# A change to a kernel

A Trainium2 kernel in Tile for eight cores. Each change is traced through the code before it is run; then its result is given, and at the end why.

## The inputs

From the reference program:

~~~python
kernel_name = 'mk_prb_d1_jaxref_r4_d49618'
~~~

The reference program's inputs, by name, type and shape, before any split over the cores:

~~~text
L0_attn_x: bfloat16 [8, 1024, 256]
L0_attn_W_in: bfloat16 [256, 512]
L0_attn_b_in: bfloat16 [512]
L0_attn_conv_w: bfloat16 [256, 1, 4]
L0_attn_conv_b: bfloat16 [256]
L0_attn_W_bc: bfloat16 [256, 32]
L0_attn_b_bc: bfloat16 [32]
L0_attn_W_dt: bfloat16 [256, 256]
L0_attn_b_dt: bfloat16 [256]
L0_attn_A_log: bfloat16 [256, 16]
L0_attn_D: bfloat16 [256]
L0_attn_W_out: bfloat16 [256, 256]
L0_attn_b_out: bfloat16 [256]
L0_attn_ln_g: bfloat16 [256]
L0_attn_ln_b: bfloat16 [256]
L0_ffn_gate_w: bfloat16 [256, 8]
L0_ffn_w1: bfloat16 [8, 256, 512]
L0_ffn_b1: bfloat16 [8, 512]
L0_ffn_ln1_g: bfloat16 [8, 512]
L0_ffn_ln1_b: bfloat16 [8, 512]
L0_ffn_w2: bfloat16 [8, 512, 256]
L0_ffn_b2: bfloat16 [8, 256]
L0_ffn_ln_g: bfloat16 [256]
L0_ffn_ln_b: bfloat16 [256]
~~~

## The kernel

This version passes the check below. Parts that the changes do not touch are left out, as marked.

~~~python
from concourse import bass, mybir
from concourse.masks import make_identity
BF = mybir.dt.bfloat16
F32 = mybir.dt.float32
I32 = mybir.dt.int32
U32 = mybir.dt.uint32
ALU = mybir.AluOpType
ACT = mybir.ActivationFunctionType
AX = mybir.AxisListType
ENG = mybir.EngineType
EPS = 1e-5
NT = 8
NS = 23
BATCHES = [list(range(0, 6)), list(range(6, 12)), list(range(12, 18)), list(range(18, 23))]
# ... lines 15 to 20 left out
def kernel(tc, ins, outs):
    nc = tc.nc
    V, S, G, T = nc.vector, nc.scalar, nc.gpsimd, nc.tensor
    dma = nc.sync.dma_start
    i_ = lambda n: ins["L0_" + n]
    with (
        tc.sbuf_pool(name="const", bufs=1) as cp,
        tc.sbuf_pool(name="work", bufs=1) as wp,
        tc.psum_pool(name="psum", bufs=1) as pp,
        tc.tile_pool(name="dram", bufs=1, space=bass.MemoryType.DRAM) as dp,
        tc.manual_schedule(engines={ENG.Activation, ENG.PE, ENG.DVE, ENG.Pool}),
    ):
        def pm(shape, dt, name):
            return pp.tile(shape, dt, name=name, bufs=4, tag="m")
        ident = cp.tile([128, 128], BF, name="ident")
        make_identity(nc, ident[:])
        eps_c = cp.tile([128, 1], F32, name="eps_c")
        V.memset(eps_c[:], EPS)
        ones = cp.tile([128, 128], BF, name="ones")
        V.memset(ones[:], 1.0)
        x_sb = cp.tile([128, NT, 256], BF, name="x_sb", tag="x_sb")
        xv = i_("attn_x")[0].rearrange("(k p) d -> p k d", p=128)
        w_in = cp.tile([128, 2, 512], BF, name="w_in")
        dma(out=x_sb[:, 0:2, :], in_=xv[:, 0:2, :])
        dma(out=x_sb[:, 2:4, :], in_=xv[:, 2:4, :])
# ... lines 46 to 75 stand in the diff
        ys_d = dp.tile([NS * 128, 256], BF, name="ys_d")
        dma(out=xs_d[:, :].rearrange("(j p) d -> p j d", p=128), in_=zt[:].unsqueeze(1).to_broadcast([128, NS, 256]))
        b1e = cp.tile([8, 512], BF, name="b1e")
# ... lines 79 to 86 stand in the diff
        V.memset(b_outr[:], 0.0)
        cwf = cp.tile([128, 2, 4], F32, name="cwf")
        G.tensor_copy(cwf[:], cw[:])
        dconv = cp.tile([128, 2, 4, 128], BF, name="dconv")
        for h in range(2):
            for j in range(4):
                G.tensor_scalar(dconv[:, h, j, :], ident[:], cwf[:, h, j:j + 1], None, op0=ALU.mult)
        cvf = cp.tile([128, 10], F32, name="cvf")
        G.tensor_copy(cvf[:], cv[:])
        b_in, conv_b, b_dt, dvec = cvf[:, 0:4], cvf[:, 4:6], cvf[:, 6:8], cvf[:, 8:10]
        b_bccf = cp.tile([16, 1], F32, name="b_bccf")
        G.tensor_copy(b_bccf[:], b_bcc[:])
        xs = cp.tile([128, 2, 1027], BF, name="xs", tag="xs")
        V.memset(xs[:, :, 0:3], 0.0)
        mhalf = cp.tile([128, 8], F32, name="mhalf")
        V.memset(mhalf[:], -0.5)
        mv = cp.tile([128, NT, 2], F32, name="mv")
# ... lines 104 to 113 stand in the diff
            V.reciprocal(rstd0[:, c * 4:c * 4 + 4], rstd0[:, c * 4:c * 4 + 4])
            for k in range(c * 4, c * 4 + 4):
                V.tensor_scalar(xn[:, k, :], x_sb[:, k, :], mv[:, k, 0:1], rstd0[:, k:k + 1], op0=ALU.subtract, op1=ALU.mult)
        def x_trans(c, kp, act):
            pt = pm([128, 2, 2, 128], BF, "pt")
            for kk in range(2):
                k = c * 4 + kp * 2 + kk
                for h in range(2):
                    T.transpose(pt[:, h, kk, :], xn[:, k, h * 128:(h + 1) * 128], ident[:])
            k0 = c * 4 + kp * 2
            o, p = xnT[:, :, k0 * 128:(k0 + 2) * 128], pt[:].rearrange("p h k t -> p h (k t)")
            S.activation(o, p, ACT.Identity) if act else V.tensor_copy(o, p)
# ... lines 126 to 130 left out
        uT = cp.tile([128, NT, 256], BF, name="uT")
        btok = cp.tile([128, NT, 16], F32, name="btok")
        cT = cp.tile([16, 1024], BF, name="cT")
        c_d = dp.tile([16, 1024], BF, name="c_d")
        cbc = {}
        def in_proj(c, o):
            p = pm([128, 512], F32, "pin")
            for k in range(2):
                T.matmul(p[:], w_in[:, k, o * 128:(o + 1) * 128], xnT[:, k, CS[c]], start=k == 0, stop=k == 1)
            return p
        def ssm_in(c, h, act):
            p = in_proj(c, h)
            o = xs[:, h, 3 + c * 512:3 + (c + 1) * 512]
            if act:
                S.activation(o, p[:], ACT.Identity, bias=b_in[:, h:h + 1])
            else:
                V.tensor_scalar(o, p[:], b_in[:, h:h + 1], None, op0=ALU.add)
        def conv(c, h):
            p = pm([128, 512], F32, "pcv")
            for j in range(4):
                T.matmul(p[:], dconv[:, h, j, :], xs[:, h, c * 512 + j:c * 512 + j + 512], start=j == 0, stop=j == 3)
            S.activation(xc[:, h, CS[c]], p[:], ACT.Silu, bias=conv_b[:, h:h + 1])
        def gate_in(c, o):
            p = in_proj(c, 2 + o)
            S.activation(gate[:, o, CS[c]], p[:], ACT.Silu, bias=b_in[:, 2 + o:3 + o])
        def c_proj(c, act):
            sl = CS[c]
            p = pm([128, 512], F32, "pct")
            for k in range(2):
                T.matmul(p[:16, :], w_bc[:, k, 16:32], xc[:, k, sl], start=k == 0, stop=k == 1)
            if act:
                S.activation(cT[:, sl], p[:16, :], ACT.Identity, bias=b_bccf[:, 0:1])
            else:
                V.tensor_scalar(cT[:, sl], p[:16, :], b_bccf[:, 0:1], None, op0=ALU.add)
            dma(out=c_d[:, sl], in_=cT[:, sl])
        def c_bcast(c, q):
            t = wp.tile([128, 4, 512], BF, name="cbc", bufs=4)
            dma(out=t[:], in_=c_d[q * 4:q * 4 + 4, CS[c]].partition_broadcast(128))
            cbc[c, q] = t
        def b_proj(c):
            pb = pm([128, 4, 16], F32, "pb")
            for k in range(4):
                tk = slice(c * 512 + k * 128, c * 512 + (k + 1) * 128)
                for kk in range(2):
                    T.matmul(pb[:, k, :], xc[:, kk, tk], w_bc[:, kk, 0:16], start=kk == 0, stop=False)
                T.matmul(pb[:, k, :], ones[:], b_bcr[:, 0:16], start=False, stop=True)
            V.tensor_copy(btok[:, c * 4:c * 4 + 4, :], pb[:])
        def dt_proj(c, h):
            sl = CS[c]
            p = pm([128, 512], F32, "pdt")
            for k in range(2):
                T.matmul(p[:], w_dt[:, k, h * 128:(h + 1) * 128], xc[:, k, sl], start=k == 0, stop=k == 1)
            S.activation(dt[:, h, sl], p[:], ACT.Softplus, bias=b_dt[:, h:h + 1])
        def u_mul(c, h):
            V.tensor_tensor(u[:, h, CS[c]], dt[:, h, CS[c]], xc[:, h, CS[c]], op=ALU.mult)
        def u_trans(c, kp, act):
            pt = pm([128, 2, 2, 128], BF, "ptu")
            for h in range(2):
                for kk in range(2):
                    k = c * 4 + kp * 2 + kk
                    T.transpose(pt[:, kk, h, :], u[:, h, k * 128:(k + 1) * 128], ident[:])
# ... lines 192 to 262 stand in the diff
            for e2 in e2s:
                V.memset(e2[:], 0.0)
                V.memset(e2[:, 0:1], 1.0)
        w_out = cp.tile([128, 2, 256], BF, name="w_out")
        def bcast(name, n):
            t = cp.tile([128, n], BF, name="bc_" + name)
            dma(out=t[:], in_=i_(name)[:].partition_broadcast(128))
            return t
        late = {}
        def late_loads():
            dma(out=b2e[:8, :], in_=i_("ffn_b2")[:, :])
            dma(out=brows[1:2], in_=i_("ffn_ln1_b")[:, :].unsqueeze(0))
            dma(out=w_out[:], in_=i_("attn_W_out")[:, :].rearrange("(k p) o -> p k o", p=128))
            dma(out=b_outr[0:1, :], in_=i_("attn_b_out")[:].unsqueeze(0))
            for n in ("attn_ln_g", "attn_ln_b", "ffn_ln_g", "ffn_ln_b"):
                late[n] = bcast(n, 256)
        def expert_biases():
            b1s = cp.tile([8, 2], F32, name="b1s")
            b2s = b1s
            V.tensor_reduce(b1s[:, 0:1], b1e[:], axis=AX.X, op=ALU.add)
            V.tensor_scalar(b1s[:, 0:1], b1s[:, 0:1], 1.0 / 512, None, op0=ALU.mult)
            V.tensor_scalar(b1e[:], b1e[:], b1s[:, 0:1], None, op0=ALU.subtract)
            V.tensor_reduce(b2s[:, 1:2], b2e[:8], axis=AX.X, op=ALU.add)
# ... lines 286 to 296 stand in the diff
            V.tensor_scalar(wos[:], wos[:], 1.0 / 256, None, op0=ALU.mult)
            for k in range(2):
                V.tensor_scalar(w_out[:, k, :], w_out[:, k, :], wos[:, k:k + 1], None, op0=ALU.subtract)
            bos = cp.tile([1, 1], F32, name="bos")
            V.tensor_reduce(bos[:], b_outr[0:1, :], axis=AX.X, op=ALU.add)
            V.tensor_scalar(bos[:], bos[:], 1.0 / 256, None, op0=ALU.mult)
            V.tensor_scalar(b_outr[0:1, :], b_outr[0:1, :], bos[:, 0:1], None, op0=ALU.subtract)
        xb = cp.tile([128, NT, 256], BF, name="xb")
        def residual():
            beb = cp.tile([128, 256], BF, name="beb")
            V.tensor_tensor(beb[:], late["attn_ln_b"][:], late["ffn_ln_b"][:], op=ALU.add)
            V.tensor_tensor(xb[:], x_sb[:], beb[:].unsqueeze(1).to_broadcast([128, NT, 256]), op=ALU.add)
        m8 = cp.tile([128, NT, 8], F32, name="m8")
        ix = cp.tile([128, NT, 8], U32, name="ix")
        ixf = cp.tile([128, NT, 2], F32, name="ixf")
        oh = cp.tile([128, NT * 2, 8], F32, name="oh")
        ohv = oh[:].rearrange("p (k s) e -> p k s e", s=2)
        mask = cp.tile([128, 9, 8], BF, name="mask")
        mf = mask[:].rearrange("p k e -> p (k e)")
        cum = cp.tile([128, 9, 8], F32, name="cum")
        pr = cp.tile([128, NT, 2, 8], F32, name="pr")
        pos = cp.tile([128, NT, 2], U32, name="pos")
        eti = cp.tile([1, NS], I32, name="eti")
        wts = cp.tile([128, NT, 2], F32, name="wts")
        combb = cp.tile([128, NT, 8], BF, name="combb")
        combT = cp.tile([128, NT, 128], BF, name="combT")
        def route_top():
# ... lines 324 to 329 stand in the diff
            V.tensor_tensor(oh[:], iota8[:].unsqueeze(1).to_broadcast([128, NT * 2, 8]), ixf[:].rearrange("p k s -> p (k s)").unsqueeze(2).to_broadcast([128, NT * 2, 8]), op=ALU.is_equal)
            V.tensor_tensor(mask[:, 0:8, :], ohv[:, :, 0, :], ohv[:, :, 1, :], op=ALU.add)
        def route_count():
            pc = pm([128, 9, 8], F32, "pc")
            pcf = pc[:].rearrange("p k e -> p (k e)")
            T.matmul(pcf, lst[:], mf, start=True, stop=False, skip_group_check=True)
            for s in range(1, 9):
                T.matmul(pcf[:, s * 8:72], ones[:], mf[:, 0:72 - s * 8], start=False, stop=s == 8, skip_group_check=True)
            V.tensor_copy(cum[:], pc[:])
        def route_pos():
            ti = cp.tile([128, 8], I32, name="ti")
            V.tensor_scalar(ti[:], cum[:, 8, :], 127.0, None, op0=ALU.add)
# ... lines 342 to 347 left out
            V.tensor_tensor_scan(tinc[:], one8[:], tf[:], 0.0, op0=ALU.mult, op1=ALU.add)
            base = cp.tile([128, 8], F32, name="base")
            V.tensor_tensor(base[:], tinc[:], tf[:], op=ALU.subtract)
            V.tensor_scalar(base[:], base[:], 128.0, None, op0=ALU.mult)
            V.tensor_tensor(cum[:, 0:8, :], cum[:, 0:8, :], base[:].unsqueeze(1).to_broadcast([128, 8, 8]), op=ALU.add)
            V.tensor_tensor(pr[:], ohv, cum[:, 0:8, :].unsqueeze(2).to_broadcast([128, 8, 2, 8]), op=ALU.mult)
            posf = cp.tile([128, NT, 2], F32, name="posf")
            V.tensor_reduce(posf[:], pr[:], axis=AX.X, op=ALU.add)
            V.tensor_copy(pos[:], posf[:])
            late["tinc"] = tinc
        def route_tiles():
            cmp = cp.tile([1, NS, 8], F32, name="cmp")
            V.tensor_tensor(cmp[:], late["tinc"][0:1, :].unsqueeze(1).to_broadcast([1, NS, 8]), iotas[:].unsqueeze(2).to_broadcast([1, NS, 8]), op=ALU.is_le)
            etf = cp.tile([1, NS], F32, name="etf")
            V.tensor_reduce(etf[:], cmp[:], axis=AX.X, op=ALU.add)
            V.tensor_scalar(eti[:], etf[:], 7.0, None, op0=ALU.min)
        def route_w1():
            V.tensor_tensor(wts[:, :, 1], m8[:, :, 1], m8[:, :, 0], op=ALU.subtract)
            S.activation(wts[:, :, 1], wts[:, :, 1], ACT.Exp)
        def route_w2():
            V.tensor_scalar(wts[:, :, 0], wts[:, :, 1], 1.0, None, op0=ALU.add)
            V.reciprocal(wts[:, :, 0], wts[:, :, 0])
            V.tensor_tensor(wts[:, :, 1], wts[:, :, 1], wts[:, :, 0], op=ALU.mult)
            V.tensor_tensor(pr[:], ohv, wts[:].unsqueeze(3).to_broadcast([128, NT, 2, 8]), op=ALU.mult)
            V.tensor_tensor(combb[:], pr[:, :, 0, :], pr[:, :, 1, :], op=ALU.add)
            V.memset(combT[:], 0.0)
        def route_comb():
            ptc = pm([128, NT, 128], BF, "ptc")
            for k in range(NT):
                T.transpose(ptc[:8, k, :], combb[:, k, :], ident[:])
            S.activation(combT[:8], ptc[:8], ACT.Identity)
        scat = []
        def scatter(k):
            for s in range(2):
                ii = G.indirect_dma_start(out=xs_d[:, :], out_offset=bass.IndirectOffsetOnAxis(ap=pos[:, k, s:s + 1], axis=0), in_=xn[:, k, :], in_offset=None)
                if scat:
                    tc.declare_no_dep(ii.ins, group="scat", reason="rows are distinct")
                tc.add_to_no_dep_group("scat", ii.ins)
                scat.append(ii)
# ... lines 387 to 397 stand in the diff
            if j == 0:
                state["ss", b] = wp.tile([128, 6], F32, name="ss", bufs=2)
            e = T.value_load(eti[0:1, i:i + 1], min_val=0, max_val=7)
            state["e", i] = e
            x = xg[b][:, j, :]
            pt = pm([128, 2, 128], BF, "pxt")
            for k in range(2):
                T.transpose(pt[:, k, :], x[:, k * 128:(k + 1) * 128], ident[:])
            xt = wp.tile([128, 2, 128], BF, name="xt", bufs=3)
            S.activation(xt[:], pt[:], ACT.Identity)
            state["xt", i] = xt
# ... lines 409 to 420 stand in the diff
            r = wp.tile([128, 6], F32, name="mr", bufs=2)
            G.tensor_scalar(t[:, :n], state["ss", b][:, :n], EPS, None, op0=ALU.add)
            G.tensor_tensor(r[:, :n], t[:, :n], mhalf[:, :n], op=ALU.pow)
            for j in range(n):
                G.tensor_tensor(e2s[j][:, 1:2], t[:, j:j + 1], r[:, j:j + 1], op=ALU.mult)
            state["r", b] = r
        def st_b(i):
            b, j = i // 6, i % 6
            dg = wp.tile([128, 128], BF, name="dg", bufs=2)
            V.tensor_scalar(dg[:], ident[:], state["r", b][:, j:j + 1], None, op0=ALU.mult)
            x = xg[b][:, j, :]
            px = pm([128, 3, 128], F32, "px")
            for k in range(2):
                T.matmul(px[:, k, :], x[:, k * 128:(k + 1) * 128], dg[:], start=True, stop=True)
            T.matmul(px[:, 2, :], e2s[j][:], dg[:], start=True, stop=True)
            xst = wp.tile([128, 3, 128], BF, name="xst", bufs=6)
            S.activation(xst[:], px[:], ACT.Identity)
            state["xst", i] = xst
        def st_c1(i):
            e, xst = state["e", i], state["xst", i]
            pt = pm([128, 4, 128], F32, "pmm")
# ... lines 442 to 448 stand in the diff
            state["gl", i] = gl
        def st_c2(i):
# ... lines 451 to 459 stand in the diff
            sq = wp.tile([128, 256], BF, name="sqn", bufs=2)
            ss = wp.tile([128, 1], F32, name="ssn", bufs=4)
            S.activation(sq[:], p[:], ACT.Square, scale=1.0 / 16, accum_out=ss[:])
            t = wp.tile([128, 1], F32, name="tn", bufs=4)
            r = wp.tile([128, 1], F32, name="rn", bufs=4)
            G.tensor_scalar(t[:], ss[:], EPS, None, op0=ALU.add)
            G.tensor_tensor(r[:], t[:], mhalf[:, 0:1], op=ALU.pow)
            return r
        def norm2(p, r, gb, k, out):
            o = wp.tile([128, 256], BF, name="o", bufs=2)
            V.scalar_tensor_tensor(o[:], p[:], r[:], gb[:], op0=ALU.mult, op1=ALU.mult)
            V.tensor_tensor(out[:, k, :], xb[:, k, :], o[:], op=ALU.add)
        def moe_get(k):
            yg_ = []
            for s in range(2):
                t = wp.tile([128, 256], BF, name="yge", bufs=6)
                G.indirect_dma_start(out=t[:], out_offset=None, in_=ys_d[:, :], in_offset=bass.IndirectOffsetOnAxis(ap=pos[:, k, s:s + 1], axis=0))
                yg_.append(t)
            state["yg", k] = yg_
        def moe_mm(k):
            p = pm([128, 256], F32, "pmo")
            T.matmul(p[:], combT[:, k, :], b2e[:], start=True, stop=False)
            T.matmul(p[:], ident[:], xn[:, k, :], start=False, stop=False)
            for s in range(2):
                dg = wp.tile([128, 128], BF, name="dgw", bufs=3)
                V.tensor_scalar(dg[:], ident[:], wts[:, k, s:s + 1], None, op0=ALU.mult)
                T.matmul(p[:], dg[:], state["yg", k][s][:], start=False, stop=s == 1)
            state["mo", k] = (p, norm1(p))
        def moe_fin(k, out):
            p, r = state["mo", k]
            norm2(p, r, late["ffn_ln_g"], k, out)
        def mam_mm(k):
            tk = slice(k * 128, (k + 1) * 128)
            p = pm([128, 256], F32, "pmo")
            for h in range(2):
                T.matmul(p[:], yg[:, h, tk], w_out[:, h, :], start=h == 0, stop=False)
            T.matmul(p[:], ones[:], b_outr[:], start=False, stop=False)
            T.matmul(p[:], ident[:], xn[:, k, :], start=False, stop=True)
            state["ma", k] = (p, norm1(p))
        def mam_fin(k, out):
            p, r = state["ma", k]
            norm2(p, r, late["attn_ln_g"], k, out)
# ... lines 502 to 506 left out
        def at(j, f, *a):
            plan.setdefault(j, []).append((f, a))
        def do_exp(j):
            c, h, n = steps[j]
            dA = wp.tile([128, 512], BF, name="dA", bufs=LOOK + 2)
            S.activation(dA[:], dt[:, h, CS[c]], ACT.Exp, scale=aneg[:, h, n:n + 1])
            dAs[j] = dA
        def do_bd(c, n):
            t = wp.tile([128, 4, 128], BF, name="bdiag", bufs=5)
            G.affine_select(out=t[:], in_=btok[:, c * 4:c * 4 + 4, n:n + 1].to_broadcast([128, 4, 128]), compare_op=ALU.is_equal, fill=0.0, base=0, pattern=[[0, 4], [-1, 128]], channel_multiplier=1)
            bd[c, n] = t
        def do_b(j):
            c, h, n = steps[j]
            p = pp.tile([128, 512], F32, name="bps", bufs=2)
            for k in range(4):
                T.matmul(p[:, k * 128:(k + 1) * 128], uT[:, c * 4 + k, h * 128:(h + 1) * 128], bd[c, n][:, k, :], start=True, stop=True)
            pbs[j] = p
        def do_scan(j):
            c, h, n = steps[j]
            hs = wp.tile([128, 512], BF, name="hs", bufs=4)
            V.tensor_tensor_scan(hs[:], dAs[j][:], pbs[j][:], 0.0 if c == 0 else hend[:, h, n:n + 1], op0=ALU.mult, op1=ALU.add)
            hss[j] = hs
        def do_c(j):
            c, h, n = steps[j]
            hc = wp.tile([128, 512], BF, name="hc", bufs=4)
            eng = V if j in DVEC else G
            eng.tensor_tensor(hc[:], hss[j][:], cbc[c, n // 4][:, n % 4, :], op=ALU.mult)
            hcs[j] = hc
            if c == 0:
                G.tensor_copy(hend[:, h, n:n + 1], hss[j][:, 511:512])
        def do_y(j):
            c, h, n = steps[j]
            if n == 0:
                pys[c, h] = pp.tile([128, 512], F32, name="y", bufs=2)
                T.matmul(pys[c, h][:], dD[:, h, :], xc[:, h, CS[c]], start=True, stop=False)
            py = pys[c, h]
# ... lines 543 to 618 stand in the diff
            ne += 1
        do_b(0)
        for j in range(64 + 6):
            lim = 0
            while j < 64 and ne < 64 and (ne <= j + 1 or (ne < j + LOOK and lim < 3 and j not in WIN)):
                do_exp(ne)
                ne += 1
                lim += 1
            if j + 1 < 64:
                do_b(j + 1)
            if j < 64:
                do_scan(j)
            if 1 <= j < 65:
                do_c(j - 1)
            nb = j // 2 + 2
            if j % 2 == 0 and nb < 32:
                do_bd(nb // 16, nb % 16)
            for f, a in plan.get(j, ()):
# ... lines 637 to 660 stand in the diff
~~~

## The check

Each version is built for the chip and then run in the instruction-level simulator with its race detector on. The run must end, and the outputs must be finite and agree with the reference within bounds. A version can fail by a data race, a semaphore race, a deadlock, NaN or inf, wrong values, a read of memory that it has not written, or a refusal by the build. The simulator fills memory that was never written with NaN and refuses most reads of bytes that still belong to an earlier tile. Tile gives a tile its slot at its first write; tiles of one tag take their slots in the order in which the code first writes them, while other ready work may be reordered; a deadlock over slots is found when the kernel is built.

## Change 1, to the kernel above

~~~diff
--- before.py
+++ after.py
@@ -46,30 +46,34 @@
         cw = cp.tile([128, 2, 4], BF, name="cw")
         dma(out=cw[:], in_=i_("attn_conv_w")[:, 0, :].rearrange("(k p) j -> p k j", p=128))
         dma(out=w_in[:], in_=i_("attn_W_in")[:, :].rearrange("(k p) o -> p k o", p=128))
+        a_log = cp.tile([128, 2, 16], BF, name="a_log")
+        dma(out=a_log[:], in_=i_("attn_A_log")[:, :].rearrange("(k p) n -> p k n", p=128))
         cv = cp.tile([128, 10], BF, name="cv")
         for nm, a, b in (("attn_b_in", 0, 4), ("attn_conv_b", 4, 6), ("attn_b_dt", 6, 8), ("attn_D", 8, 10)):
             dma(out=cv[:, a:b], in_=i_(nm)[:].rearrange("(k p) -> p k", p=128))
+        w1o = cp.tile([128, 2, 512], BF, name="w1o", tag="w1o")
+        dma(out=w1o[:], in_=i_("ffn_w1")[0].rearrange("(k p) h -> p k h", p=128))
         dma(out=x_sb[:, 4:8, :], in_=xv[:, 4:8, :])
+        w2o = cp.tile([128, 4, 256], BF, name="w2o", tag="w2o")
+        dma(out=w2o[:], in_=i_("ffn_w2")[0].rearrange("(k p) d -> p k d", p=128))
         w_bc = cp.tile([128, 2, 32], BF, name="w_bc")
         dma(out=w_bc[:], in_=i_("attn_W_bc")[:, :].rearrange("(k p) o -> p k o", p=128))
         w_dt = cp.tile([128, 2, 256], BF, name="w_dt")
         dma(out=w_dt[:], in_=i_("attn_W_dt")[:, :].rearrange("(k p) o -> p k o", p=128))
+        gate_w = cp.tile([128, 2, 8], BF, name="gate_w")
+        dma(out=gate_w[:], in_=i_("ffn_gate_w")[:, :].rearrange("(k p) o -> p k o", p=128))
         b_bcc = cp.tile([16, 1], BF, name="b_bcc")
         dma(out=b_bcc[:], in_=i_("attn_b_bc")[16:32].unsqueeze(1))
         b_bcr = cp.tile([128, 32], BF, name="b_bcr")
         V.memset(b_bcr[:], 0.0)
         dma(out=b_bcr[0:1, :], in_=i_("attn_b_bc")[:].unsqueeze(0))
-        a_log = cp.tile([128, 2, 16], BF, name="a_log")
-        dma(out=a_log[:], in_=i_("attn_A_log")[:, :].rearrange("(k p) n -> p k n", p=128))
-        w1o = cp.tile([128, 2, 512], BF, name="w1o", tag="w1o")
-        dma(out=w1o[:], in_=i_("ffn_w1")[0].rearrange("(k p) h -> p k h", p=128))
+        pid = nc.sync.partition_id()
         gown = cp.tile([128, 512], BF, name="gown")
-        pid = nc.sync.partition_id()
         dma(out=gown[:], in_=i_("ffn_ln1_g")[bass.ds(pid, 1), :].rearrange("o h -> (o h)").partition_broadcast(128))
-        w2o = cp.tile([128, 4, 256], BF, name="w2o", tag="w2o")
-        dma(out=w2o[:], in_=i_("ffn_w2")[0].rearrange("(k p) d -> p k d", p=128))
-        gate_w = cp.tile([128, 2, 8], BF, name="gate_w")
-        dma(out=gate_w[:], in_=i_("ffn_gate_w")[:, :].rearrange("(k p) o -> p k o", p=128))
+        b1row = cp.tile([128, 512], BF, name="b1row")
+        dma(out=b1row[:], in_=i_("ffn_b1")[bass.ds(pid, 1), :].rearrange("o h -> (o h)").partition_broadcast(128))
+        b1col = cp.tile([128, 4], BF, name="b1col")
+        dma(out=b1col[:], in_=i_("ffn_b1")[bass.ds(pid, 1), :].rearrange("o (j p) -> p (o j)", p=128))
         zt = cp.tile([128, 256], BF, name="zt")
         V.memset(zt[:], 0.0)
         xs_d = dp.tile([NS * 128, 256], BF, name="xs_d")
@@ -79,8 +83,7 @@
         dma(out=b1e[:], in_=i_("ffn_b1")[:, :])
         g1e = cp.tile([8, 512], BF, name="g1e")
         dma(out=g1e[:], in_=i_("ffn_ln1_g")[:, :])
-        brows = cp.tile([128, 8, 512], BF, name="brows")
-        V.memset(brows[:], 0.0)
+        brows = cp.tile([128, 8, 512], BF, name="brows", tag="brows")
         b2e = cp.tile([128, 256], BF, name="b2e")
         V.memset(b2e[:], 0.0)
         b_outr = cp.tile([128, 256], BF, name="b_outr")
@@ -104,10 +107,12 @@
         xn = cp.tile([128, NT, 256], BF, name="xn")
         xnT = cp.tile([128, 2, 1024], BF, name="xnT", tag="xnT")
         rstd0 = cp.tile([128, NT], F32, name="rstd0")
+        sts = {}
         def ln_stats(k):
-            st = wp.tile([128, 6], F32, name="st", bufs=3)
-            V.bn_stats(st[:], x_sb[:, k, :])
-            V.bn_aggr(mv[:, k, :], st[:])
+            sts[k] = wp.tile([128, 6], F32, name="st", bufs=4)
+            V.bn_stats(sts[k][:], x_sb[:, k, :])
+        def ln_aggr(k):
+            V.bn_aggr(mv[:, k, :], sts[k][:])
         def ln_sqrt(c):
             S.activation(rstd0[:, c * 4:c * 4 + 4], mv[:, c * 4:c * 4 + 4, 1], ACT.Sqrt, bias=eps_c[:])
         def ln_apply(c):
@@ -192,71 +197,13 @@
             k0 = c * 4 + kp * 2
             o, p = uT[:, k0:k0 + 2, :], pt[:].rearrange("p k h t -> p k (h t)")
             S.activation(o, p, ACT.Identity) if act else V.tensor_copy(o, p)
-        for k in range(4):
-            ln_stats(k)
-        ln_sqrt(0)
-        ln_apply(0)
-        x_trans(0, 0, False)
-        x_trans(0, 1, True)
-        for k in range(4, 8):
-            ln_stats(k)
-        ln_sqrt(1)
-        ssm_in(0, 0, False)
-        ssm_in(0, 1, True)
-        junk = cp.tile([128, 1], F32, name="junk")
-        S.activation(junk[:], eps_c[:], ACT.Silu)
-        ln_apply(1)
-        pay = cp.tile([128, 3072], BF, name="pay", tag="pay")
-        w1c = pay[:, 0:1024].rearrange("p (k h) -> p k h", k=2)
-        w1g = pay[:, 1024:2048].rearrange("p (k h) -> p k h", k=2)
-        w2c = pay[:, 2048:3072].rearrange("p (k d) -> p k d", k=4)
-        rs = cp.tile([128, 6], F32, name="rs")
-        sqj = wp.tile([128, 512], BF, name="sq", bufs=1)
-        for k in range(2):
-            S.activation(sqj[:], w1o[:, k, :], ACT.Identity, scale=1.0 / 512, accum_out=rs[:, k:k + 1])
-        for k in range(4):
-            S.activation(sqj[:, 0:256], w2o[:, k, :], ACT.Identity, scale=1.0 / 256, accum_out=rs[:, 2 + k:3 + k])
-        conv(0, 0)
-        conv(0, 1)
-        x_trans(1, 0, False)
-        x_trans(1, 1, False)
-        for k in range(2):
-            V.tensor_scalar(w1c[:, k, :], w1o[:, k, :], rs[:, k:k + 1], None, op0=ALU.subtract)
-            V.tensor_tensor(w1g[:, k, :], w1c[:, k, :], gown[:], op=ALU.mult)
-        for k in range(4):
-            V.tensor_scalar(w2c[:, k, :], w2o[:, k, :], rs[:, 2 + k:3 + k], None, op0=ALU.subtract)
-        pg = pm([128, NT, 8], F32, "pg")
-        for k in range(NT):
-            for kk in range(2):
-                T.matmul(pg[:, k, :], xnT[:, kk, k * 128:(k + 1) * 128], gate_w[:, kk, :], start=kk == 0, stop=kk == 1)
-        lg = cp.tile([128, NT, 8], F32, name="lg")
-        V.tensor_copy(lg[:], pg[:])
-        c_proj(0, False)
-        c_bcast(0, 0)
-        dt_proj(0, 0)
-        dt_proj(0, 1)
-        b_proj(0)
-        u_mul(0, 0)
-        u_mul(0, 1)
-        aneg = cp.tile([128, 2, 16], F32, name="aneg")
-        S.activation(aneg[:], a_log[:], ACT.Exp)
-        V.tensor_scalar(aneg[:], aneg[:], -1.0, None, op0=ALU.mult)
-        u_trans(0, 0, False)
-        u_trans(0, 1, False)
-        wall = cp.tile([128, 3, 8, 1024], BF, name="wall", tag="wall")
-        gather = tc.collective(replica_groups=[list(range(8))], shared_outs=[wall[:]], sems=3)
-        def w_gather(q, cc):
-            cc.remote_dma_broadcast_einops(wall[:, q], pay[:, q * 1024:(q + 1) * 1024], remote_sem=cc.sems[q], repeat="R p f -> S p R f")
-            cc.wait_inc(cc.sems[q], 16, acquire=[wall[:, q]])
         lst = cp.tile([128, 128], BF, name="lst")
-        sel3 = cp.tile([128, 128], BF, name="sel3")
         iota8 = cp.tile([128, 8], F32, name="iota8")
         iotas = cp.tile([1, NS], F32, name="iotas")
         e2s = [cp.tile([128, 128], BF, name=f"e2_{i}") for i in range(6)]
         dD = cp.tile([128, 2, 128], BF, name="dD")
         def consts():
             G.affine_select(out=lst[:], in_=ones[:], compare_op=ALU.is_gt, fill=0.0, base=0, pattern=[[1, 128]], channel_multiplier=-1)
-            G.affine_select(out=sel3[:], in_=ones[:], compare_op=ALU.is_equal, fill=0.0, base=-2, pattern=[[0, 128]], channel_multiplier=1)
             G.iota(iota8[:], [[1, 8]], base=0, channel_multiplier=0, allow_small_or_imprecise_dtypes=True)
             G.iota(iotas[:], [[1, NS]], base=0, channel_multiplier=0, allow_small_or_imprecise_dtypes=True)
         def consts2():
@@ -286,11 +233,9 @@
             V.tensor_scalar(b2s[:, 1:2], b2s[:, 1:2], 1.0 / 256, None, op0=ALU.mult)
             V.tensor_scalar(b2e[:8], b2e[:8], b2s[:, 1:2], None, op0=ALU.subtract)
             V.tensor_tensor(g1e[:], g1e[:], b1e[:], op=ALU.mult)
-            b1_d = dp.tile([2, 8, 512], BF, name="b1_d")
-            dma(out=b1_d[0], in_=b1e[:])
-            dma(out=b1_d[1], in_=g1e[:])
-            dma(out=brows[2:3], in_=b1_d[0].unsqueeze(0))
-            dma(out=brows[0:1], in_=b1_d[1].unsqueeze(0))
+            b1_d = dp.tile([8, 512], BF, name="b1_d")
+            dma(out=b1_d[:], in_=g1e[:])
+            dma(out=brows[0:1], in_=b1_d[:].unsqueeze(0))
         def out_weights():
             wos = cp.tile([128, 2], F32, name="wos")
             V.tensor_reduce(wos[:], w_out[:], axis=AX.X, op=ALU.add)
@@ -324,6 +269,7 @@
             V.memset(mask[:, 8, :], 0.0)
             for k in range(NT):
                 V.max(m8[:, k, :], lg[:, k, :])
+            for k in range(NT):
                 V.max_index(ix[:, k, :], m8[:, k, :], lg[:, k, :])
         def route_mask():
             V.tensor_copy(ixf[:], ix[:, :, 0:2])
@@ -387,11 +333,114 @@
         xg = []
         def load_slots(b):
             tl = BATCHES[b]
-            t = cp.tile([128, len(tl), 256], BF, name=f"xg{b}", tag=["xg0", "xg1", "x_sb", "xnT"][b])
-            ld = dma(out=t[:], in_=xs_d[tl[0] * 128:(tl[-1] + 1) * 128, :].rearrange("(j p) d -> p j d", p=128))
+            t = cp.tile([128, len(tl), 258], BF, name=f"xg{b}")
+            G.memset(t[:, :, 256:257], 1.0)
+            ld = dma(out=t[:, :, 0:256], in_=xs_d[tl[0] * 128:(tl[-1] + 1) * 128, :].rearrange("(j p) d -> p j d", p=128))
             for sc in scat:
                 sync_dep(tc, ld, sc)
             xg.append(t)
+        pay = cp.tile([128, 516 + 2048], BF, name="pay", tag="pay")
+        mview = pay[:, 0:516].rearrange("p (k d) -> p k d", k=2)
+        w1g = pay[:, 516:1540].rearrange("p (k h) -> p k h", k=2)
+        w2c = pay[:, 1540:2564].rearrange("p (k d) -> p k d", k=4)
+        w1c = cp.tile([128, 2, 512], BF, name="w1c")
+        w1T = cp.tile([128, 4, 256], BF, name="w1T")
+        rs = cp.tile([128, 8], F32, name="rs")
+        b1cc = cp.tile([128, 4], BF, name="b1cc")
+        sqj = wp.tile([128, 512], BF, name="sqj", bufs=1)
+        def w1_sums():
+            for k in range(2):
+                S.activation(sqj[:], w1o[:, k, :], ACT.Identity, scale=1.0 / 512, accum_out=rs[:, k:k + 1])
+        def w2_sums():
+            for k in range(4):
+                S.activation(sqj[:, 0:256], w2o[:, k, :], ACT.Identity, scale=1.0 / 256, accum_out=rs[:, 2 + k:3 + k])
+            S.activation(sqj[:], b1row[:], ACT.Identity, scale=-1.0 / 512, accum_out=rs[:, 6:7])
+        def w1_centre():
+            for k in range(2):
+                V.tensor_scalar(w1c[:, k, :], w1o[:, k, :], rs[:, k:k + 1], None, op0=ALU.subtract)
+        def w_fold():
+            for k in range(2):
+                V.tensor_tensor(w1g[:, k, :], w1c[:, k, :], gown[:], op=ALU.mult)
+            for k in range(4):
+                V.tensor_scalar(w2c[:, k, :], w2o[:, k, :], rs[:, 2 + k:3 + k], None, op0=ALU.subtract)
+        def m_trans():
+            S.activation(sqj[:], b1row[:], ACT.Square, bias=rs[:, 6:7], accum_out=rs[:, 7:8])
+            V.tensor_scalar(b1cc[:], b1col[:], rs[:, 6:7], None, op0=ALU.add)
+            V.memset(mview[:, :, 257:258], 0.0)
+            V.tensor_scalar(mview[:, 0, 257:258], rs[:, 7:8], 1.0 / (512 * 128), None, op0=ALU.mult)
+            pt = pm([128, 4, 256], BF, "pwt")
+            for j in range(4):
+                for k in range(2):
+                    T.transpose(pt[:, j, k * 128:(k + 1) * 128], w1c[:, k, j * 128:(j + 1) * 128], ident[:])
+            S.activation(w1T[:], pt[:], ACT.Identity)
+        def m_mul():
+            for k in range(2):
+                p = pm([128, 256], F32, "pM")
+                pv = pm([128, 2], F32, "pv")
+                for j in range(4):
+                    T.matmul(p[:], w1T[:, j, k * 128:(k + 1) * 128], w1T[:, j, :], start=j == 0, stop=j == 3)
+                for j in range(4):
+                    T.matmul(pv[:, 0:1], w1T[:, j, k * 128:(k + 1) * 128], b1cc[:, j:j + 1], start=j == 0, stop=j == 3)
+                S.activation(mview[:, k, 0:256], p[:], ACT.Identity, scale=1.0 / 512)
+                S.activation(mview[:, k, 256:257], pv[:, 0:1], ACT.Identity, scale=2.0 / 512)
+        pg_ = {}
+        def gating():
+            pg = pm([128, NT, 8], F32, "pg")
+            for k in range(NT):
+                for kk in range(2):
+                    T.matmul(pg[:, k, :], xnT[:, kk, k * 128:(k + 1) * 128], gate_w[:, kk, :], start=kk == 0, stop=kk == 1)
+            pg_[0] = pg
+        lg = cp.tile([128, NT, 8], F32, name="lg")
+        aneg = cp.tile([128, 2, 16], F32, name="aneg")
+        junk = cp.tile([128, 1], F32, name="junk")
+        S.activation(aneg[:], a_log[:], ACT.Exp)
+        for k in range(4):
+            ln_stats(k)
+        for k in range(4):
+            ln_aggr(k)
+        ln_sqrt(0)
+        ln_apply(0)
+        w1_sums()
+        x_trans(0, 0, False)
+        x_trans(0, 1, True)
+        V.tensor_scalar(aneg[:], aneg[:], -1.0, None, op0=ALU.mult)
+        ssm_in(0, 0, False)
+        ssm_in(0, 1, True)
+        for k in range(4, 8):
+            ln_stats(k)
+        for k in range(4, 8):
+            ln_aggr(k)
+        ln_sqrt(1)
+        S.activation(junk[:], eps_c[:], ACT.Silu)
+        ln_apply(1)
+        conv(0, 0)
+        conv(0, 1)
+        w1_centre()
+        x_trans(1, 0, False)
+        x_trans(1, 1, False)
+        c_proj(0, False)
+        c_bcast(0, 0)
+        b_proj(0)
+        gating()
+        dt_proj(0, 0)
+        dt_proj(0, 1)
+        V.tensor_copy(lg[:], pg_[0][:])
+        consts()
+        route_top()
+        route_w1()
+        route_mask()
+        w2_sums()
+        u_mul(0, 0)
+        u_mul(0, 1)
+        u_trans(0, 0, False)
+        u_trans(0, 1, False)
+        walls = [cp.tile([128, 8, n], BF, name=f"wall{q}", tag=f"wall{q}") for q, n in enumerate((516, 1024, 1024))]
+        wm, wg, w2 = walls
+        gather = tc.collective(replica_groups=[list(range(8))], shared_outs=[w[:] for w in walls], sems=3)
+        def w_gather(q, cc):
+            o = pay[:, (0, 516, 1540)[q]:(516, 1540, 2564)[q]]
+            cc.remote_dma_broadcast_einops(walls[q][:], o, remote_sem=cc.sems[q], repeat="R p f -> S p R f")
+            cc.wait_inc(cc.sems[q], 16, acquire=[walls[q][:]])
         state = {}
         def st_a1(i):
             b, j = i // 6, i % 6
@@ -409,12 +458,12 @@
         def st_a2(i):
             b, j = i // 6, i % 6
             e, xt = state["e", i], state["xt", i]
-            ph = pm([128, 512], F32, "ph")
-            for k in range(2):
-                T.matmul(ph[:], xt[:, k, :], wall[:, 0, bass.ds(e, 1), k * 512:(k + 1) * 512], start=k == 0, stop=False)
-            T.matmul(ph[:], sel3[:], brows[:, bass.ds(e, 1), :], start=False, stop=True)
-            sq = wp.tile([128, 512], BF, name="sq", bufs=1)
-            S.activation(sq[:], ph[:], ACT.Square, scale=512 ** -0.5, accum_out=state["ss", b][:, j:j + 1])
+            ph = pm([128, 257], F32, "ph")
+            for k in range(2):
+                T.matmul(ph[:], xt[:, k, :], wm[:, bass.ds(e, 1), k * 258:k * 258 + 257], start=k == 0, stop=False)
+            T.matmul(ph[:, 256:257], ones[:], wm[:, bass.ds(e, 1), 257:258], start=False, stop=True)
+            sq = wp.tile([128, 257], BF, name="sq", bufs=1)
+            V.scalar_tensor_tensor(sq[:], ph[:], 1.0, xg[b][:, j, 0:257], op0=ALU.mult, op1=ALU.mult, accum_out=state["ss", b][:, j:j + 1])
         def st_r(b):
             n = len(BATCHES[b])
             t = wp.tile([128, 6], F32, name="mt", bufs=2)
@@ -442,7 +491,7 @@
             for j in range(4):
                 hj = slice(j * 128, (j + 1) * 128)
                 for k in range(2):
-                    T.matmul(pt[:, j, :], wall[:, 1, bass.ds(e, 1), k * 512 + j * 128:k * 512 + (j + 1) * 128], xst[:, k, :], start=k == 0, stop=False)
+                    T.matmul(pt[:, j, :], wg[:, bass.ds(e, 1), k * 512 + j * 128:k * 512 + (j + 1) * 128], xst[:, k, :], start=k == 0, stop=False)
                 T.matmul(pt[:, j, :], brows[:, bass.ds(e, 1), hj], xst[:, 2, :], start=False, stop=True)
             gl = wp.tile([128, 4, 128], BF, name="gl", bufs=2)
             S.activation(gl[:], pt[:], ACT.Gelu)
@@ -451,9 +500,11 @@
             e, gl = state["e", i], state["gl", i]
             py_ = pm([128, 256], F32, "pye")
             for j in range(4):
-                T.matmul(py_[:], gl[:, j, :], wall[:, 2, bass.ds(e, 1), j * 256:(j + 1) * 256], start=j == 0, stop=j == 3)
-            ye = wp.tile([128, 256], BF, name="ye", bufs=2)
-            V.tensor_copy(ye[:], py_[:])
+                T.matmul(py_[:], gl[:, j, :], w2[:, bass.ds(e, 1), j * 256:(j + 1) * 256], start=j == 0, stop=j == 3)
+            state["py", i] = py_
+        def st_c3(i):
+            ye = wp.tile([128, 256], BF, name="ye", bufs=3)
+            V.tensor_copy(ye[:], state["py", i][:])
             dma(out=ys_d[i * 128:(i + 1) * 128, :], in_=ye[:])
         ob = cp.tile([128, NT, 256], BF, name="ob", tag="pay")
         def norm1(p):
@@ -543,76 +594,93 @@
             T.matmul(py[:], ident[:], hcs[j][:], start=False, stop=n == 15)
             if n == 15:
                 V.tensor_tensor(yg[:, h, CS[c]], py[:], gate[:, h, CS[c]], op=ALU.mult)
-        DVEC = set(range(0, 64, 2)) | set(range(5, 17))
-        at(0, consts)
-        at(0, route_top)
-        at(0, route_w1)
-        at(1, route_mask)
-        at(2, route_count)
-        at(3, route_pos)
+        DVEC = set(range(0, 9)) | set(range(49, 64))
+        at(0, route_count)
+        at(1, route_pos)
+        at(1, m_trans)
+        at(2, m_mul)
+        at(2, w_fold)
         at(3, late_loads)
         for k in range(8):
-            at(4 + k, scatter, k)
-        at(4, route_tiles)
-        at(5, route_w2)
-        at(6, route_comb)
-        at(6, consts2)
-        at(11, lambda: [load_slots(b) for b in range(2)])
-        at(0, c_bcast, 0, 1)
-        at(1, c_bcast, 0, 2)
-        at(2, c_bcast, 0, 3)
-        at(6, ssm_in, 1, 0, True)
-        at(7, ssm_in, 1, 1, True)
-        at(8, conv, 1, 0)
-        at(9, conv, 1, 1)
-        at(10, gate_in, 0, 0)
-        at(10, gate_in, 0, 1)
-        at(11, gate_in, 1, 0)
-        at(11, gate_in, 1, 1)
-        at(12, dt_proj, 1, 0)
-        at(12, dt_proj, 1, 1)
-        at(13, u_mul, 1, 0)
-        at(13, u_mul, 1, 1)
-        at(13, c_proj, 1, True)
-        at(14, b_proj, 1)
-        at(14, u_trans, 1, 0, True)
-        at(15, u_trans, 1, 1, True)
-        at(9, expert_biases)
+            at(2 + (k * 3) // 4, scatter, k)
+        at(3, route_tiles)
+        at(3, route_w2)
+        at(4, route_comb)
+        at(4, consts2)
+        at(8, lambda: [load_slots(b) for b in range(4)])
+        at(3, c_bcast, 0, 1)
+        at(4, c_bcast, 0, 2)
+        at(5, c_bcast, 0, 3)
+        at(4, ssm_in, 1, 0, True)
+        at(5, ssm_in, 1, 1, True)
+        at(6, conv, 1, 0)
+        at(6, conv, 1, 1)
+        at(7, gate_in, 0, 0)
+        at(7, gate_in, 0, 1)
+        at(8, gate_in, 1, 0)
+        at(8, gate_in, 1, 1)
+        at(8, dt_proj, 1, 0)
+        at(8, dt_proj, 1, 1)
+        at(10, u_mul, 1, 0)
+        at(10, u_mul, 1, 1)
+        at(12, c_proj, 1, True)
+        at(13, b_proj, 1)
+        at(13, u_trans, 1, 0, True)
+        at(14, u_trans, 1, 1, True)
+        at(7, expert_biases)
         at(14, out_weights)
         at(15, residual)
-        at(16, lambda: [load_slots(b) for b in range(2, 4)])
         for q in range(4):
             at(18 + 3 * q, c_bcast, 1, q)
-        WIN = set(range(8, 13))
+        WIN = {5, 6, 7, 8}
         for b, tl in enumerate(BATCHES):
-            s0 = 16 + 9 * b
+            s0 = 10 + 9 * b
             for q, i in enumerate(tl):
-                a = s0 + [0, 0, 1, 2, 3, 4][q]
+                a = s0 + [0, 0, 1, 1, 2, 3][q]
                 at(a, st_a1, i)
                 at(a + 1, st_a2, i)
-                at(s0 + 7 + q // 2, st_b, i)
-                cs = s0 + 9 + [0, 1, 1, 2, 3, 3][q]
-                at(cs, st_c1, i)
-                at(cs + 1, st_c2, i)
-            at(s0 + 6, st_r, b)
-            WIN |= set(range(s0 + 9, s0 + 13))
+                at(s0 + 6 + q // 2, st_b, i)
+                at(s0 + 7 + q, st_c1, i)
+                at(s0 + 8 + q, st_c2, i)
+                at(s0 + 9 + q, st_c3, i)
+            at(s0 + 5, st_r, b)
+            WIN |= set(range(s0 + 7, s0 + 7 + len(tl)))
         for k in range(4):
             at(35 + k, mam_mm, k)
             at(36 + k, mam_fin, k, xb)
         for k in range(NT):
-            a = 58 + k
+            a = 51 + k
             at(a, moe_get, k)
-            at(a + 2, moe_mm, k)
-            at(a + 3, moe_fin, k, ob if k < 4 else xb)
-        cc = gather.__enter__()
-        w_gather(0, cc)
+            at(a + 3, moe_mm, k)
+            at(a + 4, moe_fin, k, ob if k < 4 else xb)
         for n in range(2):
             do_bd(0, n)
-        w_gather(1, cc)
         for h in range(2):
             G.tensor_scalar(dD[:, h, :], ident[:], dvec[:, h:h + 1], None, op0=ALU.mult)
-        at(2, w_gather, 2, cc)
-        at(2, lambda: gather.__exit__(None, None, None))
+        opened = {}
+        def open_gather():
+            opened["g"] = gather.__enter__()
+        def close_gather():
+            gather.__exit__(None, None, None)
+        at(3, open_gather)
+        at(3, lambda: w_gather(0, opened["g"]))
+        at(6, lambda: w_gather(1, opened["g"]))
+        at(8, lambda: w_gather(2, opened["g"]))
+        at(8, close_gather)
+        every = []
+        def open_send():
+            every.extend(cp.tile([128, 8, 512], BF, name=f"every{q}", tag=("wall0", "wall1", "wall2", "brows")[q]) for q in range(4))
+            opened["s"] = tc.collective(replica_groups=[list(range(8))], shared_outs=[t[:] for t in every], sems=4)
+            opened["f"] = opened["s"].__enter__()
+        def send(q):
+            opened["f"].remote_dma_broadcast_einops(every[q][:], ob[:, 2 * q:2 * q + 2, :].rearrange("p k d -> p (k d)"), remote_sem=opened["f"].sems[q], repeat="R p f -> S p R f")
+            opened["f"].wait_inc(opened["f"].sems[q], 16, acquire=[every[q][:]])
+            for k in range(2):
+                t0 = (2 * q + k) * 128
+                dma(out=outs[0][:, t0:t0 + 128, :].rearrange("r p d -> p r d"), in_=every[q][:, :, k * 256:(k + 1) * 256])
+        at(56, open_send)
+        at(60, send, 0)
+        at(62, send, 1)
         ne = 0
         while ne < LOOK // 2:
             do_exp(ne)
@@ -637,24 +705,15 @@
                 f(*a)
             if 3 <= j < 67:
                 do_y(j - 3)
-        every = cp.tile([128, 4, 8, 512], BF, name="every", tag="wall")
-        fin = tc.collective(replica_groups=[list(range(8))], shared_outs=[every[:]], sems=4)
-        cc = fin.__enter__()
-        def send(q):
-            cc.remote_dma_broadcast_einops(every[:, q], ob[:, 2 * q:2 * q + 2, :].rearrange("p k d -> p (k d)"), remote_sem=cc.sems[q], repeat="R p f -> S p R f")
-            cc.wait_inc(cc.sems[q], 16, acquire=[every[:, q]])
-            for k in range(2):
-                t0 = (2 * q + k) * 128
-                dma(out=outs[0][:, t0:t0 + 128, :].rearrange("r p d -> p r d"), in_=every[:, q, :, k * 256:(k + 1) * 256])
-        for k in range(4, 8):
-            mam_mm(k)
         for j in range(64 + 6, 80):
             for f, a in plan.get(j, ()):
                 f(*a)
-        send(0)
-        send(1)
         for k in range(4, 8):
-            mam_fin(k, ob)
-            if k % 2:
-                send(k // 2)
-        fin.__exit__(None, None, None)
+            mam_mm(k)
+            if k > 4:
+                mam_fin(k - 1, ob)
+                if k == 6:
+                    send(2)
+        mam_fin(7, ob)
+        send(3)
+        opened["s"].__exit__(None, None, None)
~~~

### Trace

1. Hunks in order.
 - Loads: reordered; `b1row`, `b1col` added.
 - `brows`: gains `tag="brows"`, loses `V.memset(brows[:], 0.0)`.
 - LayerNorm: `ln_stats` split into stats and aggr, tag `st` bufs 4.
 - Prologue: moved below `load_slots`; `sel3` and the single `wall` removed.
 - `expert_biases`: `b1_d` shrinks to [8, 512]; the write of `brows[2:3]` is removed.
 - `route_top`: loop split.
 - `load_slots`: own tiles, 258 wide, with a ones column.
 - New: `pay` of 2564 columns, `m_trans`, `m_mul`, `walls`.
 - `st_a2`: variance by the quadratic form, 257 columns.
 - `st_c1`, `st_c2`: read `wg`, `w2`; `st_c3` split off.
 - Plan: new times; gather opened at step 3; sends at 60, 62 and in the tail; `every{q}` on tags `wall0..2` and `brows`.

2. LayerNorm stats. `sts[k]` uses four `st` slots. The first four trips fill slots 0 to 3, then four aggregations read them; k=4 reuses slot 0 after `ln_aggr(0)`. DVE is in the manual order, and the aggregations stand ahead of the second group, so no slot cycle exists.

3. `pay`. `mview` is columns 0:516, two rows of 258. Columns 0:256 and 256:257 come from `m_mul` for k=0 and 1; column 257 is set by `V.memset(mview[:, :, 257:258], 0.0)`, then by a scalar for k=0. `w1g` covers 516:1540 and `w2c` 1540:2564, both in `w_fold` at step 2. Does the gather read anything unwritten? `w_gather(0)` is at step 3, after `m_mul` at step 2; 516, 1024 and 1024 columns are covered exactly. That question closes on the counts.

4. `st_a2` arithmetic. `ph` is 257 fp32, 1028 bytes, one bank. The two k matmuls give x·M in columns 0:256 and v·x's factor in 256; the `ones` matmul adds the sum over 128 partitions of column 257, which is rs7/(512·128) on each, hence rs7/512. Multiplying by `xg[b][:, j, 0:257]`, whose column 256 is one, and summing gives the variance. `rs[:, 6:7]` is minus the mean of b1, so `b1cc` and the Square are centred. Column 257 of `xg` is unwritten, but the read stops at 257. DVE takes one PSUM tensor and one SBUF tensor, which the Trainium skill's PSUM page allows. The values agree.

5. PSUM slots. Tag `m` has 4 banks, `bps` 2, `y` 2: 8 in all. `pwt` is 4·256·2 = 2048 bytes, one bank. `m_mul` takes `pM` and `pv` per k, both read by ACT directly afterwards. `gating` holds `pg` across two `dt_proj` tiles, then `V.tensor_copy(lg[:], pg_[0][:])`: three live at most. `state["py"]` lives one step until `st_c3`. The tail holds `pmo` for k-1 and k. No printed point needs a fifth before a release.

6. SBUF reuse. `wall0` is 8·516·2 = 8256 bytes and `every0` 8192. `every3` reuses `brows` at 8192. The last `st_c1` is batch 3, s0 = 37, step 37+7+4 = 48, and `open_send` is at step 56, so the order permits release. `ob` reuses `pay` after the gather at step 8; its first write is `moe_fin(0)` at step 55. The walls total 41024 bytes against 49152 earlier, so the growth elsewhere is small.

7. Sends. `send(0)` at 60 reads `ob` rows 0 and 1, written at 55 and 56; `send(1)` at 62 reads rows 2 and 3, written at 57 and 58. In the tail, `send(2)` follows `mam_fin(4)` and `mam_fin(5)`; `send(3)` follows `mam_fin(7)`. Those rows are all written.

8. `brows`: who writes its 128 partitions? Printed writers now are `dma(out=brows[1:2], in_=i_("ffn_ln1_b")...)` in `late_loads` at step 3 and `dma(out=brows[0:1], in_=b1_d[:].unsqueeze(0))` in `expert_biases` at step 7. Partition 2 lost its load, and partitions 2 to 127 lost the memset. The tag is first used here, so nothing else fills those bytes under that name.

9. Is the whole height still read? `st_c1` keeps `T.matmul(pt[:, j, :], brows[:, bass.ds(e, 1), hj], xst[:, 2, :], start=False, stop=True)`. The partition slice is `:`, so K = 128, and partitions 2 to 127 enter the stationary operand. The first trip is i=0 at step 17, j=0, columns 0:128; all later trips do likewise.

10. Could zeros in the other operand save it? `e2s[j]` is memset to zero, with column 0 one and column 1 set in `st_r`. So `xst[:, 2, :]` is zero on rows 2 to 127, and with finite rubbish the product would vanish. Unwritten memory is NaN in this simulator, however, and 0·NaN is NaN; every element of `pt` would be spoiled, then Gelu and `ys_d`. The zero factor therefore does not close the question.

11. Does another printed line clear `brows`? `consts2` holds only the `e2` memsets; `b2e` and `b_outr` keep their own memsets, and `brows` lacks one. The left-out blocks are unchanged by the diff, and the earlier code carried its memset at the allocation. No printed line writes rows 2 to 127 before step 17.

12. Weighing. The removal went with dropping `sel3`, the reader of row 2, but `st_c1` still contracts over all 128 rows. The read at step 17 of bytes never written is certain on every schedule; NaN would only be its consequence. The other changed places close. The forecast is a failure by reading unwritten memory in `brows`.

Verdict before the run: it reads memory that it has not written, or goes out of bounds (chance of passing: 5 in 100).

### Result

The version read memory that it had not written, or went out of bounds.

~~~text
concourse.bass_interp.WorkerFailure: Worker process crashed during simulation: 1 (exit code 1), 2 (exit code 1), 3 (exit code 1), 4 (exit code 1), 5 (exit code 1), 6 (exit code 1), 7 (exit code 1), 8 (exit code 1)
Worker 1 raised RuntimeError: Attempt to read data for sbuf tensor brows_163 (id: 27) accessed memory that's partially uninitialized
(The other workers' errors are in this exception's `raised`, and on stderr.)
~~~

## Trying a fix

Steps 8, 9 and 11 of the trace found this fault. The message's `brows_163` is that tile, and "partially uninitialized" fits two written partitions of 128. A repair can give the other 126 a value; the `V.memset` at the allocation does so ahead of both row loads.

~~~diff
--- before.py
+++ after.py
@@ -85,4 +85,5 @@
         dma(out=g1e[:], in_=i_("ffn_ln1_g")[:, :])
         brows = cp.tile([128, 8, 512], BF, name="brows", tag="brows")
+        V.memset(brows[:], 0.0)
         b2e = cp.tile([128, 256], BF, name="b2e")
         V.memset(b2e[:], 0.0)
~~~

The memset covers all 128 partitions before the DMAs into rows 0 and 1, so the matmul in `st_c1` reads only written bytes, with zeros on rows 2 to 127. It needs no new tile, slot or PSUM bank. The remaining risk is a second fault later in the run, hidden by the crash: the quadratic variance, the second collective over reused tags, or the output sends. The trace found those places in order, so a pass is likely. Chance of passing: 87 in 100.

The patched version passed the check.

The pass confirms that the two rows of `brows` plus a zeroed rest are enough, and that nothing later in the run was hidden; the patched version was not run on a chip. It cures the fault, since rows 2 to 127 hold real zeros. It takes back the removal of the memset and makes both row loads wait for it again. The other place to mend is `st_c1`, by contracting over rows 0 and 1 of both operands; that was not tested.

## Why change 1 failed

The rule is in the check's own words: a version fails by "a read of memory that it has not written", whatever the other operand holds. Before the change, `V.memset(brows[:], 0.0)` at the allocation protected the matmul in `st_c1`.

On a chip (not run), `xst[:, 2, :]` is zero on rows 2 to 127, because `e2s` has only columns 0 and 1 set. Finite leftovers would therefore cancel, while NaN or inf patterns would spoil `pt`.

The trace in hindsight. Steps 8 and 9 decided it, and they hold. In step 6, "so the growth elsewhere is small" does not follow: the walls save 8128 bytes per partition, while `w1c`, `w1T`, `b1row` and the own tiles of `xg2` and `xg3` add 2048 + 2048 + 1024 + 3096 + 2580 = 10796, which the trace did not count.

Step 10 rightly refused the zero factor as a defence; the run stopped at the read, so the NaN spread it describes was not seen. Step 11 leaned partly on left-out lines; the message settles that none of them filled the whole of `brows`. The values in step 4 and the sends in step 7 were not settled by the failing run; the patched version passed the simulator with those lines unchanged.

To carry over. When a change deletes a whole-tile memset or any other writer of a tile, list the partitions and columns that the remaining writers fill and compare them with those that each remaining reader reads; a matmul reads every partition it contracts over. A zero in the other operand does not make an unwritten row acceptable to this check.
